# A change to a kernel

A Trainium2 kernel in raw Bass for eight cores. Each change is traced through the code before it is run; then its result is given, and at the end why.

## The inputs

From the reference program:

~~~python
kernel_name = 'mk_audio_tower_d4_tok_audfeat768_r4_a8b6ac'
~~~

The reference program's inputs, by name, type and shape, before any split over the cores:

~~~text
x: float32 [64, 64, 192]
L0_tok_w_down: float32 [192, 96]
L0_tok_b_down: float32 [96]
L0_tok_w_conv: float32 [96, 1, 4]
L0_tok_b_conv: float32 [96]
L0_tok_w_up: float32 [96, 192]
L0_tok_b_up: float32 [192]
L0_attn_in_proj_weight: float32 [576, 192]
L0_attn_in_proj_bias: float32 [576]
L0_attn_logit_scale: float32 [12, 1, 1]
L0_attn_head_scale: float32 [12, 1, 1]
L0_attn_out_w: float32 [192, 192]
L0_attn_out_b: float32 [192]
L0_ffn_gate_w: float32 [192, 8]
L0_ffn_gate_b: float32 [8]
L0_ffn_w1: float32 [8, 192, 768]
L0_ffn_b1: float32 [8, 768]
L0_ffn_w2: float32 [8, 768, 192]
L0_ffn_b2: float32 [8, 192]
L1_attn_qkv_w: float32 [576, 192]
L1_attn_qkv_b: float32 [576]
L1_attn_proj_w: float32 [192, 192]
L1_attn_proj_b: float32 [192]
L1_ffn_Wqk: float32 [192, 384]
L1_ffn_bqk: float32 [384]
L1_ffn_Wv: float32 [3, 192, 64]
L1_ffn_bv: float32 [3, 64]
L1_ffn_conv_w: float32 [64, 1, 3]
L1_ffn_conv_b: float32 [64]
L1_ffn_glob: float32 [4, 64]
L1_ffn_pos_bias: float32 [64, 64]
L1_ffn_Wg1: float32 [192, 32]
L1_ffn_bg1: float32 [32]
L1_ffn_Wg2: float32 [32, 3]
L1_ffn_bg2: float32 [3]
L1_ffn_Wp: float32 [192, 192]
L1_ffn_bp: float32 [192]
L2_attn_W_real: float32 [8, 192, 32]
L2_attn_W_imag: float32 [8, 192, 32]
L2_attn_pw1: float32 [8, 16, 192]
L2_attn_pb1: float32 [8, 16]
L2_attn_pw2: float32 [8, 16]
L2_attn_pb2: float32 [8]
L2_attn_m_real: float32 [8, 64, 32]
L2_attn_m_imag: float32 [8, 64, 32]
L2_attn_values: float32 [8, 64, 192]
L2_attn_gate_w: float32 [8, 1536]
L2_attn_gate_b: float32 [8]
L2_attn_out_w: float32 [192, 192]
L2_attn_out_b: float32 [192]
L2_attn_beta: float32 []
L2_attn_P_real: float32 [32, 32]
L2_attn_P_imag: float32 [32, 32]
L2_attn_C_real: float32 [32, 32]
L2_attn_C_imag: float32 [32, 32]
L2_attn_enc_r_w: float32 [32, 192]
L2_attn_enc_i_w: float32 [32, 192]
L2_attn_r_out_w: float32 [192, 64]
L2_attn_r_out_b: float32 [192]
L2_attn_ew1: float32 [3, 192, 192]
L2_attn_eb1: float32 [3, 192]
L2_attn_eg: float32 [3, 192]
L2_attn_ebt: float32 [3, 192]
L2_attn_ew2: float32 [3, 192, 192]
L2_attn_eb2: float32 [3, 192]
L2_attn_rw1: float32 [16, 192]
L2_attn_rb1: float32 [16]
L2_attn_rw2: float32 [3, 16]
L2_attn_rb2: float32 [3]
L2_ffn_router_w: float32 [8, 192]
L2_ffn_w1: float32 [8, 512, 192]
L2_ffn_w2: float32 [8, 192, 512]
L3_attn_w_qkv: float32 [576, 192]
L3_attn_w_proj: float32 [192, 192]
L3_attn_b_proj: float32 [192]
L3_ffn_router_w: float32 [5, 192]
L3_ffn_router_b: float32 [5]
L3_ffn_gate_w: float32 [5, 192, 256]
L3_ffn_up_w: float32 [5, 192, 256]
L3_ffn_down_w: float32 [5, 256, 192]
~~~

## The kernel

This version passes the check below. Parts that the changes do not touch are left out, as marked.

~~~python
from contextlib import ExitStack
import numpy as np
import concourse.bass as bass
from concourse import mybir
from concourse.alu_op_type import AluOpType as ALU
F32 = mybir.dt.float32
I32 = mybir.dt.int32
ACT = mybir.ActivationFunctionType
AX = mybir.AxisListType
P = 128
D = 192
C = 96
# ... lines 13 to 15 left out
T = TOK // P
CORES = 8
OWN = T // CORES
BANK = 512
# ... lines 20 to 29 left out
        self.sem = ctx.enter_context(nc.semaphore(name))
        self.primed, self.base = primed, 0
    def after(self, n):
        return self.base + self.primed + n
    def room(self, n):
        return self.base + n
    def passed(self, n):
        self.base += n
class Chain:
    def __init__(self, nc, ctx, name):
        self.sem = ctx.enter_context(nc.semaphore(name))
# ... lines 41 to 49 left out
class Core:
    def __init__(self, nc, ctx, dram):
# ... lines 52 to 54 left out
        self.T = T
        self.H = self.keep("residual", [P, T, D])
        self.ident = self.keep("identity", [P, P])
        self.ones = self.keep("ones", [P, P])
# ... lines 59 to 61 left out
        self.ps = ctx.enter_context(nc.psum_tensor("psum", [P, 8, BANK], F32))
# ... lines 63 to 77 left out
    def landing(self, name):
        if name not in self.landings:
            self.landings[name] = Count(self.nc, self.ctx, name)
        return self.landings[name]
# ... lines 82 to 86 left out
    def weights(self, mem, tag, names):
        self.w[tag] = {n: mem.enter_context(self.nc.sbuf_tensor(f"{tag}_{n}", list(self.dram[f"{tag}_{n}"].shape), F32)) for n in names}
        self.parts[tag] = self.landing(f"{tag}_weights_loaded")
# ... lines 90 to 95 left out
def norm_and_project(k, outs, loads, tag):
    nc, ps = k.nc, k.ps
    loaded = k.landing("constants_loaded")
    ones_ready, xn_ready, var_ready, std_ready = (k.count(n) for n in ("ones_ready", "xn_ready", "var_ready", "std_ready"))
    xn_transposed, xt_ready, projected = (k.count(n) for n in ("xn_transposed", "xt_ready", "projected"))
    with ExitStack() as mem:
        XN, XT = k.buffer(mem, "xn_tiles", [P, OWN, D]), k.buffer(mem, "xt_tiles", [P, OWN, NC, P])
        mv, rstd = k.mv[:, 0:OWN, :], k.rstd[:, 0:OWN]
        with nc.Block() as block:
# ... lines 105 to 110 left out
            def _(dve):
# ... lines 112 to 118 left out
                for t in range(OWN):
                    dve.tensor_scalar(XN[:, t, :], k.H[:, t, :], mv[:, t, 0:1], rstd[:, t:t + 1], ALU.subtract,
                                      ALU.mult).then_inc(xn_ready.sem, 1)
            @block.tensor
            def _(pe):
                for t in range(OWN):
                    pe.wait_ge(xn_ready.sem, xn_ready.after(t + 1))
                    for c in range(NC):
                        last = pe.transpose(ps[0:C, t, c * P:(c + 1) * P], XN[:, t, c * C:(c + 1) * C], k.ident[:, :])
# ... lines 128 to 153 left out
class Router:
    def __init__(self, k, L, E, kind, mem, lower=None, top=1, bank=0, own=None):
        self.own = own or k.T
        self.k, self.L, self.E, self.kind, self.lower, self.top, self.bank = k, L, E, kind, lower, top, bank
# ... lines 158 to 168 left out
    def vector(self, dve):
# ... lines 170 to 203 left out
        if kind == "balanced":
            dve.wait_ge(self.load_summed.sem, self.load_summed.after(1))
            dve.tensor_scalar(load_e[:, :], self.k.ps[:, self.bank, 0:E], -1.0, 1.0 - 0.9, ALU.add, ALU.mult).then_inc(self.load_used.sem, 1)
# ... lines 207 to 221 left out
    def tensor(self, pe):
        if self.kind == "balanced":
            pe.wait_ge(self.load_ready.sem, self.load_ready.after(1))
            pe.matmul(self.k.ps[:, self.bank, 0:self.E], self.k.ones[:, :], self.load_e[:, :], start=True,
# ... lines 226 to 232 left out
def experts(k, E, F, xt, w1, w2, W, func, router, tag, w1_up=None):
    nc, ps = k.nc, k.ps
    NF = F // P
    N = min(BANK, k.T * P)
# ... lines 237 to 243 left out
    per_chunk = 1 if w1_up is None else 2
    ring = 4 // per_chunk
    with ExitStack() as mem:
        hid = k.buffer(mem, "hidden", [P, 2, NF, N])
        gate = k.buffer(mem, "gate", [P, 2, N]) if w1_up is not None else None
        with nc.Block() as block:
            @block.tensor
            def _(pe):
                router.tensor(pe)
                for g in range(G):
                    def first(e):
                        for f in range(NF):
                            n = e * NF + f
                            pe.wait_ge(hidden_ready.sem, g * (E * NF) + (hidden_ready.base + hidden_ready.primed - ring + n + 1))
                            for m, w in enumerate((w1,) if w1_up is None else (w1, w1_up)):
# ... lines 259 to 262 left out
                    def second(e):
                        pe.wait_ge(hidden_ready.sem, g * (E * NF) + hidden_ready.after((e + 1) * NF))
                        for j in range(J):
                            if router.kind == "balanced" and e == 0 and 4 + j == router.bank:
# ... lines 267 to 279 left out
            def _(act):
                router.scalar(act)
                for g in range(G):
                    for e in range(E):
                        if w1_up is None:
                            act.wait_ge(expert_out.sem, g * (E * J) + expert_out.room((e + 1) * J))
                        for f in range(NF):
                            n = e * NF + f
                            act.wait_ge(hidden_in.sem, g * (E * NF) + hidden_in.after(n + 1))
                            if w1_up is None:
                                act.activation(hid[:, e % 2, f, :], ps[:, n % ring, 0:N], func).then_inc(hidden_ready.sem, 1)
                            else:
                                act.wait_ge(hidden_ready.sem, g * (E * NF) + (hidden_ready.base + hidden_ready.primed - 2 + n + 1))
                                act.activation(gate[:, n % 2, :], ps[:, (n % ring) * 2, 0:N], func).then_inc(gate_ready.sem, 1)
            @block.vector
            def _(dve):
                router.vector(dve)
                for g in range(G):
                    def up(e):
                        dve.wait_ge(expert_out.sem, g * (E * J) + expert_out.room((e + 1) * J))
                        for f in range(NF):
                            n = e * NF + f
                            dve.wait_ge(gate_ready.sem, g * (E * NF) + gate_ready.after(n + 1))
                            dve.tensor_tensor(hid[:, e % 2, f, :], gate[:, n % 2, :], ps[:, (n % ring) * 2 + 1, 0:N],
                                              ALU.mult).then_inc(hidden_ready.sem, 1)
                    def add(e):
                        for j in range(J):
                            t = g * J + j
                            h = k.H[:, bass.ds(t, 1), :]
                            dve.wait_ge(expert_added.sem, g * (E * J) + expert_added.room(e * J + j + 1))
                            dve.wait_ge(expert_out.sem, g * (E * J) + expert_out.after(e * J + j + 1))
                            dve.scalar_tensor_tensor(h, ps[:, 4 + j, 0:D], W[:, bass.ds(t, 1), e:e + 1], h, ALU.mult,
                                                     ALU.add).then_inc(expert_added.sem, 1)
                    if w1_up is not None:
                        up(0)
                    for e in range(E):
                        if w1_up is not None and e + 1 < E:
                            up(e + 1)
                        add(e)
    hidden_in.passed(G * E * NF)
    hidden_ready.passed(G * E * NF)
    expert_out.passed(G * E * J)
    expert_added.passed(G * E * J)
    if w1_up is not None:
        gate_ready.passed(G * E * NF)
def moe(k, tag, E, F, kind, top, func, gated=False, second=None, alongside=()):
    w = k.w[tag]
    with ExitStack() as mem:
        sb = lambda name, shape: mem.enter_context(k.nc.sbuf_tensor(f"{tag}_{name}", shape, F32))
        xt, W = sb("xt", [P, NC, OWN * P]), sb("weights", [P, k.T, E])
        route_tiles(k, tag, W[:, :, :], xt, alongside)
        chooser = Router(k, W[:, :, :], E, kind, mem, w["lower"], top, bank=7, own=OWN)
        k.T = OWN
        experts(k, E, F, xt, w["w1"], k.w[second or tag]["w2"], W, func, chooser, second or tag, w1_up=w["up"] if gated else None)
        chooser.finished()
def keep_busy(k, pe, bank, times):
    for _ in range(times):
        pe.matmul(k.ps[:, bank, :], k.ident[:, :], k.ident[:, :].unsqueeze(1).broadcast_to([P, BANK // P, P]), start=True, stop=True)
def routed_moe(k, mem, XN, W, w1):
    nc = k.nc
    w = k.w["f0"]
    chooser = Router(k, W[:, :, :], FE, "argmax", mem, w["lower"], 1)
    k.weights(mem, "f0b", ("w2",))
    with nc.Block() as block:
        @block.sync
        def _(sp):
            k.fetch(sp, "f0b")
        @block.vector
        def _(dve):
            chooser.vector(dve)
        @block.scalar
        def _(act):
            chooser.scalar(act)
    chooser.finished()
    owner_no = mem.enter_context(nc.sbuf_tensor("f0_owner_no", [P, SLOTS], I32))
    slot_places(k, mem, W, *(w[n] for n in ("lower", "before", "floors", "slot_no")), k.token_row, owner_no)
    slot_experts(k, mem, XN, k.token_row, owner_no, w1, k.w["f0b"]["w2"])
def slot_places(k, mem, W, lower, before, floors, slot_no, pos, owner_no):
    nc, ps = k.nc, k.ps
    sb = lambda name, shape: mem.enter_context(nc.sbuf_tensor(f"f0_{name}", shape, F32))
    ranks_in = k.count("ranks_in")
    scan = [sb(f"scan{n}", [P, T, FE]) for n in range(2)]
    tot, rank = sb("tile_totals", [P, T, FE]), sb("rank", [P, T, FE])
    full = sb("tile_filled", [P, FE, T])
    slots, starts, ends = sb("slots_of", [P, FE]), sb("starts", [P, FE]), sb("ends", [P, FE])
    prior = sb("prior", [P, FE, FE])
    past, owner = sb("past", [P, SLOTS, FE]), sb("owner", [P, SLOTS])
    pos_f = sb("pos_f", [P, T])
    flat = W[:, :, :].rearrange("p t e -> p (t e)")
    with nc.Block() as block:
        @block.tensor
        def _(pe):
            pe.matmul(ps[:, 0, 0:T * FE], before[:, :], flat, start=True, stop=True)
            pe.matmul(ps[:, 1, 0:T * FE], k.ones[:, :], flat, start=True, stop=True).then_inc(ranks_in.sem, 1)
        @block.vector
        def _(dve):
            link = lambda ins: k.dve(dve, ins)
            k.dve.start()
            dve.wait_ge(ranks_in.sem, ranks_in.after(1))
            link(dve.tensor_copy(tot[:, :, :].rearrange("p t e -> p (t e)"), ps[:, 1, 0:T * FE]))
            now, step, n = tot, 1, 0
            while step < T:
                new = scan[n % 2]
                dve.tensor_copy(new[:, 0:step, :], now[:, 0:step, :])
                link(dve.tensor_tensor(new[:, step:T, :], now[:, step:T, :], now[:, 0:T - step, :], ALU.add))
                now, step, n = new, step * 2, n + 1
            counts = now[:, T - 1, :]
            link(dve.tensor_tensor(full[:, :, :], counts.unsqueeze(2).broadcast_to([P, FE, T]),
                                   floors[:, :].unsqueeze(1).broadcast_to([P, FE, T]), ALU.is_gt))
            link(dve.tensor_reduce(slots[:, :], full[:, :, :], AX.X, ALU.add))
            link(dve.tensor_tensor(prior[:, :, :], lower[:, :].rearrange("p (e j) -> p e j", e=FE),
                                   slots[:, :].unsqueeze(1).broadcast_to([P, FE, FE]), ALU.mult))
            link(dve.tensor_reduce(starts[:, :], prior[:, :, :], AX.X, ALU.add))
            link(dve.tensor_tensor(ends[:, :], starts[:, :], slots[:, :], ALU.add))
            link(dve.tensor_scalar(starts[:, :], starts[:, :], float(P), None, ALU.mult))
            link(dve.tensor_tensor(rank[:, :, :], now[:, :, :], tot[:, :, :], ALU.subtract))
            link(dve.tensor_tensor(rank[:, :, :], rank[:, :, :], ps[:, 0, 0:T * FE].rearrange("p (t e) -> p t e", e=FE), ALU.add))
            link(dve.tensor_tensor(rank[:, :, :], rank[:, :, :], starts[:, :].unsqueeze(1).broadcast_to([P, T, FE]), ALU.add))
            link(dve.tensor_tensor(rank[:, :, :], rank[:, :, :], W[:, :, :], ALU.mult))
            link(dve.tensor_reduce(pos_f[:, :], rank[:, :, :], AX.X, ALU.add))
            link(dve.tensor_copy(pos[:, :], pos_f[:, :]))
            link(dve.tensor_tensor(past[:, :, :], ends[:, :].unsqueeze(1).broadcast_to([P, SLOTS, FE]),
                                   slot_no[:, :].unsqueeze(2).broadcast_to([P, SLOTS, FE]), ALU.is_le))
            link(dve.tensor_reduce(owner[:, :], past[:, :, :], AX.X, ALU.add))
            link(dve.tensor_scalar(owner[:, :], owner[:, :], float(FE - 1), None, ALU.min))
            link(dve.tensor_copy(owner_no[:, :], owner[:, :]))
            k.dve.end()
    ranks_in.passed(1)
def slot_experts(k, mem, XN, pos, owner_no, w1, w2):
    nc, ps, dram = k.nc, k.ps, k.dram
    sb = lambda name, shape: mem.enter_context(nc.sbuf_tensor(f"f0_{name}", shape, F32))
    RING, YRING = 2, 4
    NF = FF // P
    HALF = NF // 2
    CHUNKS = [(0, 2), (2, 7), (7, 15), (15, SLOTS)]
    chunk_of = lambda s: sum(s >= end for _, end in CHUNKS)
    own1, own2 = sb("slot_w1", [P, RING, NC * FF]), sb("slot_w2", [P, RING, NF * D])
    XS, XT = sb("x_sorted", [P, SLOTS, D]), sb("xt_slot", [P, 2, NC, P])
# ... lines 418 to 424 stand in the diff
    x_turned, xt_ready = k.count("x_slot_turned"), k.count("xt_slot_ready")
    hidden_in, gelu_ready = k.count("slot_hidden_in"), k.count("slot_gelu_ready")
    y_in, y_ready = k.count("slot_y_in"), k.count("slot_y_ready")
    y_stored = [k.landing(f"slot_y_stored{n}") for n in range(YRING)]
    with nc.Block() as block:
        @block.gpsimd
# ... lines 431 to 440 stand in the diff
            for s in range(SLOTS):
                sp.wait_ge(y_ready.sem, y_ready.after(s + 1))
                sp.dma_start(dram["routed_y"][s * P:(s + 1) * P, :], Y[:, s % YRING, :]).then_inc(y_stored[s % YRING].sem, 16)
            for n in range(YRING):
                sp.wait_ge(y_stored[n].sem, y_stored[n].after(16 * len(range(n, SLOTS, YRING))))
        @block.tensor
        def _(pe):
            def turn(s):
                n = chunk_of(s)
                pe.wait_ge(x_loaded[n].sem, x_loaded[n].after(16))
                if s >= 2:
                    pe.wait_ge(xt_ready.sem, xt_ready.after(s - 1))
                for c in range(NC):
                    last = pe.transpose(ps[0:C, s % 2, c * P:(c + 1) * P], XS[:, s, c * C:(c + 1) * C], k.ident[:, :])
                last.then_inc(x_turned.sem, 1)
            def first(s):
                pe.wait_ge(xt_ready.sem, xt_ready.after(s + 1))
                pe.wait_ge(w1_copied.sem, w1_copied.after(s + 1))
                if s == 0:
                    pe.wait_ge(ones_ready.sem, ones_ready.after(1))
                if s >= 2:
                    pe.wait_ge(gelu_ready.sem, gelu_ready.after(2 * (s - 1)))
                for f in range(NF):
                    for c in range(NC):
                        last = pe.matmul(ps[:, 2 + 2 * (s % 2) + f // HALF, f % HALF * P:(f % HALF + 1) * P],
                                         w1s[:, s % RING, c, f * P:(f + 1) * P], XT[:, s % 2, c, :], start=(c == 0), stop=(c == NC - 1))
                    if f % HALF == HALF - 1:
                        last.then_inc(hidden_in.sem, 1)
            def second(s):
                pe.wait_ge(w2_copied.sem, w2_copied.after(s + 1))
                if s >= 2:
                    pe.wait_ge(y_ready.sem, y_ready.after(s - 1))
                for f in range(NF):
                    if f % HALF == 0:
                        pe.wait_ge(gelu_ready.sem, gelu_ready.after(2 * s + f // HALF + 1))
# ... lines 476 to 481 stand in the diff
                    turn(s + 1)
                if s < SLOTS:
                    first(s)
                if s >= 1:
                    second(s - 1)
        @block.scalar
        def _(act):
            def spread(s):
                act.wait_ge(x_turned.sem, x_turned.after(s + 1))
                if s >= 2:
                    act.wait_ge(hidden_in.sem, hidden_in.after(2 * (s - 1)))
                act.copy(XT[0:C, s % 2, :, :], ps[0:C, s % 2, 0:NC * P]).then_inc(xt_ready.sem, 1)
            spread(0)
            for s in range(SLOTS):
                if s + 1 < SLOTS:
                    spread(s + 1)
                if s >= 2:
                    act.wait_ge(y_in.sem, y_in.after(s - 1))
                for h in range(2):
                    act.wait_ge(hidden_in.sem, hidden_in.after(2 * s + h + 1))
                    cols = slice(h * HALF * P, (h + 1) * HALF * P)
                    act.activation(hid[:, s % 2, cols], ps[:, 2 + 2 * (s % 2) + h, 0:HALF * P], ACT.Gelu).then_inc(gelu_ready.sem, 1)
        @block.vector
        def _(dve):
            expert = {}
            def copy_w1(s):
                expert[s] = dve.value_load(owner_no[0:1, s:s + 1], min_val=0, max_val=FE - 1)
                if s >= RING:
                    dve.wait_ge(hidden_in.sem, hidden_in.after(2 * (s - RING + 1)))
                dve.tensor_copy(own1[:, s % RING, :], w1[:, bass.ds(expert[s], 1), :]).then_inc(w1_copied.sem, 1)
            def copy_w2(s):
                if s >= RING:
                    dve.wait_ge(y_in.sem, y_in.after(s - RING + 1))
                dve.tensor_copy(own2[:, s % RING, :], w2[:, bass.ds(expert[s], 1), 0:NF * D]).then_inc(w2_copied.sem, 1)
            def add(s):
                if s >= YRING:
                    n = s % YRING
                    dve.wait_ge(y_stored[n].sem, y_stored[n].after(16 * (s // YRING)))
                dve.wait_ge(y_in.sem, y_in.after(s + 1))
                dve.tensor_tensor(Y[:, s % YRING, :], ps[:, 6 + s % 2, 0:D], w2[:, bass.ds(expert[s], 1), NF * D:(NF + 1) * D], ALU.add).then_inc(y_ready.sem, 1)
            dve.memset(XT[C:P, :, :, :], 1.0).then_inc(ones_ready.sem, 1)
            k.arrived(dve, "f0a")
            copy_w1(0)
            copy_w1(1)
            k.arrived(dve, "f0b")
            copy_w2(0)
            copy_w2(1)
            for s in range(SLOTS):
                if s + RING < SLOTS:
                    copy_w1(s + RING)
# ... lines 532 to 538 stand in the diff
        s.passed(16 * len(range(n, SLOTS, YRING)))
    ones_ready.passed(1)
    for s in (x_turned, xt_ready, y_in, y_ready, w1_copied, w2_copied):
        s.passed(SLOTS)
    for s in (hidden_in, gelu_ready):
        s.passed(2 * SLOTS)
def diagonal_blocks(ps, bank, NJ, L, eng_copy, dst_of, blocks):
    for b in blocks:
        rows = slice(b * L, (b + 1) * L)
        src = ps[rows, bank:bank + NJ, 0:3 * P].rearrange("p j (g m) -> p j g m", m=P)[:, :, :, b * L:(b + 1) * L]
        last = eng_copy(dst_of(rows).rearrange("p (j g) m -> p j g m", j=NJ), src)
    return last
def in_turns(k, depth, step, link=None):
    if link:
        link.start()
    for newest in range(k.T + depth - 1):
        tiles = [newest - n for n in range(depth)]
        step(*(n if 0 <= n < k.T else None for n in tiles))
    if link:
        link.end()
class Attention:
    G = 3
    def __init__(self, k, mem, tag, NJ, M, L, values, wo, bo, out_bank=0):
        self.k, self.NJ, self.M, self.L, self.values = k, NJ, M, L, values
        self.wo, self.bo, self.out_bank = wo, bo, out_bank
        sb = lambda name, shape: mem.enter_context(k.nc.sbuf_tensor(f"{tag}_{name}", shape, F32))
        S = self.S = NJ * self.G
        self.SC, self.PT, self.V = sb("scores", [P, 2, S, L]), sb("probs_t", [P, 2, S, P]), sb("values", [P, 2, S * M])
        self.OT, self.stat = sb("out_t", [NJ * M, 2, self.G, P]), sb("row_stat", [P, 2, S])
        self.exped, self.v_staged, self.out_ready = k.count("exped"), k.count("v_staged"), k.count("out_ready")
        self.probs_ready, self.pv_done = k.count("probs_ready", 2), k.count("pv_done", 2)
        self.ot_ready, self.out_added = k.count("ot_ready", 1), k.count("out_added", 1)
    def finished(self):
        for s in (self.exped, self.v_staged, self.probs_ready, self.pv_done, self.ot_ready, self.out_ready, self.out_added):
            s.passed(self.k.T)
    def zero(self, dve):
        self.k.dve.start()
        self.k.dve(dve, dve.memset(self.PT[:, :, :, :], 0.0))
        self.k.dve.end()
    def dve_probs(self, dve, t):
        k, L, sc, st = self.k, self.L, self.SC[:, t % 2, :, :], self.stat[:, t % 2, :]
        dve.wait_ge(self.exped.sem, self.exped.after(t + 1))
        k.dve(dve, dve.tensor_reduce(st, sc, AX.X, ALU.add))
        k.dve(dve, dve.reciprocal(st, st))
        k.dve(dve, dve.tensor_tensor(sc, sc, st.unsqueeze(2).broadcast_to([P, self.S, L]), ALU.mult))
# ... lines 584 to 605 left out
    def pe_project(self, pe, t):
# ... lines 607 to 610 left out
        pe.matmul(dst, k.ones[0:1, :], self.bo[0:1, :], start=True, stop=False)
# ... lines 612 to 653 left out
def note_stats(k, dve, tiles, last=None):
    if last is not None:
# ... lines 656 to 684 left out
class InverseRoots:
    def __init__(self, k, name):
        self.k = k
        self.stats_ready, self.var_ready, self.ready = k.landing(f"{name}_stats_ready"), k.landing(f"{name}_var_ready"), k.landing(f"{name}_rstd_ready")
# ... lines 689 to 707 left out
class CausalValues:
    def __init__(self, k, mem):
        self.k, self.w = k, k.w["f1"]
        sb = lambda name, shape: mem.enter_context(k.nc.sbuf_tensor(f"f1_{name}", shape, F32))
        self.XN, self.xt, self.VG = sb("xn", [P, 2, D]), sb("xt", [P, NC, TOK]), sb("vg", [P, T, D + 32])
        self.W, self.prod = sb("w", [P, T, 3]), sb("prod", [P, 4, 3, 32])
        self.norm = PowerNorm(k, "c")
        self.ones_ready, self.xn_ready = k.landing("ones_row_loaded"), k.count("c_xn_ready")
# ... lines 716 to 718 left out
    def ones(self, sp):
        sp.dma_start(self.xt[C:P, :, :], self.k.dram["ones_row"]).then_inc(self.ones_ready.sem, 16)
    def normalise(self, eng, t):
        if t >= 2:
            eng.wait_ge(self.x_turned.sem, self.x_turned.after(t - 1))
        self.norm.tile(eng, t, self.XN[:, t % 2, :]).then_inc(self.xn_ready.sem, 1)
    def turn(self, pe, t):
# ... lines 726 to 728 left out
        for c in range(NC):
            last = pe.transpose(self.k.ps[0:C, self.TURN_BANK, c * P:(c + 1) * P], self.XN[:, t % 2, c * C:(c + 1) * C], self.k.ident[:, :])
# ... lines 731 to 765 left out
class RoutedTiles:
    TURN_BANK, SCORE_BANK = 4, 6
    def __init__(self, k, mem, XN, W):
        self.k, self.XN, self.W, self.E = k, XN, W, W.shape[2]
# ... lines 770 to 773 left out
    def ones(self, dve):
        dve.memset(self.XR[C:P, :, :, :], 1.0).then_inc(self.ones_ready.sem, 1)
    def normalise(self, eng, t):
        self.norm.tile(eng, t, self.XN[:, t, :]).then_inc(self.xn_ready[t % 2].sem, 1)
    def turn(self, pe, t):
# ... lines 779 to 781 left out
        for c in range(NC):
            last = pe.transpose(self.k.ps[0:C, self.TURN_BANK + t % 2, c * P:(c + 1) * P], self.XN[:, t, c * C:(c + 1) * C], self.k.ident[:, :])
# ... lines 784 to 809 left out
def route_tiles(k, tag, W, xt, alongside=()):
    nc, ps = k.nc, k.ps
    E = W.shape[2]
# ... lines 813 to 816 left out
    with ExitStack() as mem:
# ... lines 818 to 821 left out
        with nc.Block() as block:
# ... lines 823 to 827 left out
            def _(pe):
                def turn(t):
# ... lines 830 to 832 left out
                    for c in range(NC):
                        last = pe.transpose(ps[0:C, t % 2, c * P:(c + 1) * P], normed(t)[:, c * C:(c + 1) * C], k.ident[:, :])
# ... lines 835 to 867 left out
def rotary_attention(k, then):
    nc, ps = k.nc, k.ps
    w = k.w["a1"]
    B = P // 32
    with ExitStack() as mem:
        sb = lambda name, shape: mem.enter_context(nc.sbuf_tensor(f"a1_{name}", shape, F32))
        XN, XT = sb("xn", [P, 2, D]), sb("xt", [P, 2, NC, P])
# ... lines 875 to 881 left out
        taken = [k.landing(f"rows_taken{n}") for n in range(RING_ROWS)]
        rows_added = k.count("a_rows_added")
        zeros_ready, fixed_ready = k.count("a_zeros_ready"), k.count("a_fixed_ready")
# ... lines 885 to 892 left out
        with nc.Block() as block:
            @block.sync
            def _(sp):
                then.ones(sp)
# ... lines 897 to 900 left out
            def _(pool):
                def take(t):
# ... lines 903 to 905 left out
                    pool.indirect_dma_start(out=k.taken[:, n, :], out_offset=None, in_=k.dram["routed_y"],
                                            in_offset=bass.IndirectOffsetOnAxis(ap=k.token_row[:, t:t + 1], axis=0)).then_inc(taken[n].sem, 16)
# ... lines 908 to 912 left out
                def normalise(t):
                    if t >= 2:
                        pool.wait_ge(x_turned.sem, x_turned.after(t - 1))
                    norm.tile(pool, t, XN[:, t % 2, :]).then_inc(xn_ready.sem, 1)
                def rotate(t):
                    pool.wait_ge(turned_in.sem, turned_in.after(t + 1))
                    if t == 0:
                        pool.wait_ge(zeros_ready.sem, zeros_ready.after(1))
# ... lines 921 to 933 left out
            def _(pe):
                def turn(t):
# ... lines 936 to 938 left out
                    for c in range(NC):
                        last = pe.transpose(ps[0:C, 0, c * P:(c + 1) * P], XN[:, t % 2, c * C:(c + 1) * C], k.ident[:, :])
# ... lines 941 to 950 left out
                def scores(t):
# ... lines 952 to 954 left out
                    for h in range(HEADS):
                        for b in range(B):
# ... lines 957 to 976 left out
                keep_busy(k, pe, 3, 12)
                k.arrived(pe, "a1")
                pe.wait_ge(zeros_ready.sem, zeros_ready.after(1))
# ... lines 980 to 983 left out
            def _(act):
# ... lines 985 to 1002 left out
                act.wait_ge(zeros_ready.sem, zeros_ready.after(1))
                act.wait_ge(fixed_ready.sem, fixed_ready.after(1))
                def place(t):
# ... lines 1006 to 1008 left out
                    for b in range(B):
# ... lines 1010 to 1015 left out
            def _(dve):
# ... lines 1017 to 1019 left out
                dve.memset(V[:, :, 0, 16:17], 1.0).then_inc(zeros_ready.sem, 1)
# ... lines 1021 to 1080 left out
        zeros_ready.passed(1)
# ... lines 1082 to 1085 left out
class MemoryFold:
    def __init__(self, k, mem):
# ... lines 1088 to 1092 left out
        self.squared, self.length_ready, self.slots_ready = k.landing("m_slots_squared"), k.landing("m_slot_length_ready"), k.landing("m_slots_ready")
        self.cleared, self.folded, self.turned, self.kept = k.landing("m_cleared"), k.landing("m_folded"), k.landing("m_slots_turned"), k.landing("m_fold_kept")
    VALUES_BANKS, SLOTS_BANKS = (2, 7), (0, 1)
    def square(self, act):
# ... lines 1097 to 1120 left out
    def fold(self, pe):
        k, ps, w = self.k, self.k.ps, self.k.w["a2"]
        k.arrived(pe, "a2")
        for n in range(4):
            bank = self.VALUES_BANKS[n // 2]
            for c in range(NC):
                pe.matmul(ps[:, bank, (n % 2) * D:(n % 2 + 1) * D], w["vt"][:, c, n, :], w["wout"][:, c, :], start=(c == 0), stop=(c == NC - 1))
# ... lines 1128 to 1132 left out
        for bank, name in zip(self.SLOTS_BANKS, ("m1", "m2")):
            for g in range(4):
                last = pe.transpose(ps[:, bank, g * P:(g + 1) * P], w[name][:, g, :, :].rearrange("p a d -> p (a d)"), k.ident[:, :])
        last.then_inc(self.turned.sem, 1)
    def keep(self, act):
        ps = self.k.ps
# ... lines 1139 to 1146 left out
        for n, bank in enumerate(self.SLOTS_BANKS):
            for j in range(2):
                rows = slice(64 * j, 64 * j + 64)
                src = ps[rows, bank, :].rearrange("p (g s) -> p g s", g=4)[:, :, rows]
# ... lines 1151 to 1157 left out
def causal_mixture(k, first, fold, roots):
    nc, ps = k.nc, k.ps
    w = k.w["f1"]
    E, HD, B = 3, 64, P // 32
    with ExitStack() as mem:
# ... lines 1163 to 1177 left out
        with nc.Block() as block:
# ... lines 1179 to 1228 left out
            def _(act):
# ... lines 1230 to 1244 left out
                fold.square(act)
# ... lines 1246 to 1248 left out
            def _(dve):
# ... lines 1250 to 1260 left out
                def shift(t):
# ... lines 1262 to 1265 left out
                    for b in range(B):
# ... lines 1267 to 1281 left out
                def turn_probs(t):
# ... lines 1283 to 1285 left out
                    for b in range(B):
# ... lines 1287 to 1315 left out
def transport_attention(k):
    nc = k.nc
    with ExitStack() as mem:
# ... lines 1319 to 1330 left out
        with nc.Block() as block:
            @block.tensor
            def _(pe):
                def step(new, old):
                    if old is not None:
                        a.pe_project(pe, old)
                    if new is not None:
# ... lines 1338 to 1340 left out
            def _(dve):
                a.zero(dve)
                def step(new, old):
                    if new is not None:
                        a.dve_probs(dve, new)
                    if old is not None:
# ... lines 1347 to 1349 left out
            def _(act):
                def step(new, old):
                    if new is not None:
                        act.wait_ge(a.probs_ready.sem, a.probs_ready.room(new + 1))
                        act.activation(a.SC[:, new % 2, :, :], Z[:, new, :, :], ACT.Exp, scale=0.25).then_inc(a.exped.sem, 1)
                    if old is not None:
# ... lines 1356 to 1362 left out
def transport_kernel(k, mem, Q, K, off):
    nc, ps = k.nc, k.ps
# ... lines 1365 to 1377 left out
    with nc.Block() as block:
        @block.scalar
        def _(act):
# ... lines 1381 to 1383 left out
            def step(new, old):
                if old is not None:
# ... lines 1386 to 1388 left out
                if new is not None:
# ... lines 1390 to 1397 left out
        def _(dve):
# ... lines 1399 to 1406 left out
            def step(new, old):
                if new is not None:
# ... lines 1409 to 1414 left out
                if old is not None:
# ... lines 1416 to 1424 left out
        def _(pe):
            def step(new, old):
                if old is not None:
# ... lines 1428 to 1430 left out
                if new is not None:
# ... lines 1432 to 1434 left out
                    for g in range(3):
                        last = pe.transpose(ps[:, p, g * P:(g + 1) * P], QN[:, p, g * P:(g + 1) * P], k.ident[:, :])
# ... lines 1437 to 1445 left out
    nc, ps = k.nc, k.ps
# ... lines 1447 to 1523 left out
def cosine_attention(k, xt, XF, WF):
    nc, ps = k.nc, k.ps
    w = k.w["a0"]
    L, VT, RAW = 64, 12, 8
    with ExitStack() as mem:
# ... lines 1529 to 1535 left out
        limit_ready, scale_ready, zeros_ready, fixed_ready = k.count("s_limit_ready"), k.count("s_scale_ready"), k.count("s_zeros_ready"), k.count("s_fixed_ready")
# ... lines 1537 to 1545 left out
        with nc.Block() as block:
            @block.gpsimd
            def _(pool):
                pool.memset(QN[:, :, :, :], 0.0)
                pool.memset(V[:, :, :, :, 16:HP], 0.0).then_inc(zeros_ready.sem, 1)
                pool.wait_ge(zeros_ready.sem, zeros_ready.after(1))
                pool.memset(V[0:L, :, :, 0, 16:17], 1.0).then_inc(zeros_ready.sem, 1)
                pool.wait_ge(zeros_ready.sem, zeros_ready.after(2))
# ... lines 1554 to 1565 left out
            def _(pe):
# ... lines 1567 to 1579 left out
                def turn_qn(t):
# ... lines 1581 to 1585 left out
                    for m in range(2):
                        for g in range(3):
                            src = QN[:, t % 2, HEADS * m + 4 * g:HEADS * m + 4 * g + 4, :].rearrange("p h d -> p (h d)")
                            last = pe.transpose(ps[:, 2 + m, g * P:(g + 1) * P], src, k.ident[:, :])
# ... lines 1590 to 1601 left out
                def turn_probs(t):
# ... lines 1603 to 1606 left out
                    for m in range(2):
                        for g in range(3):
                            src = SC[:, t % 3, 6 * m + 2 * g:6 * m + 2 * g + 2, :].rearrange("p h n -> p (h n)")
                            last = pe.transpose(ps[:, 2 + m, g * P:(g + 1) * P], src, k.ident[:, :])
# ... lines 1611 to 1664 left out
            def _(dve):
# ... lines 1666 to 1707 left out
                dve.wait_ge(zeros_ready.sem, zeros_ready.after(2))
# ... lines 1709 to 1715 left out
        zeros_ready.passed(2)
# ... lines 1717 to 1725 left out
        with nc.Block() as block:
# ... lines 1727 to 1739 left out
            def _(dve):
# ... lines 1741 to 1749 left out
                then.ones(dve)
# ... lines 1751 to 1764 left out
def temporal_tokens(k, xt):
    nc, ps = k.nc, k.ps
    FR, B, N = 16, 4, 64
    SPAN = FR * B * N
    H, L = FR // 2, 64
    FRAMES = P * L // TOK
    with ExitStack() as mem:
# ... lines 1772 to 1775 left out
        hd, y, sg = sb("down_out", [C, SPAN]), sb("y", [C, B, H, N]), sb("sigmoid", [C, B, H, N])
        z, zt, XN = sb("z", [P, T, C]), sb("z_t", [C, 2, P]), sb("xn", [P, 4, D])
        scratch = k.dram["scratch"]
        down_loaded, conv_loaded, up_loaded = k.landing("tok_down_loaded"), k.landing("tok_conv_loaded"), k.landing("tok_up_loaded")
        x_loaded = [k.landing(f"x_part_loaded{n}") for n in range(B)]
        z_stored, z_loaded = k.landing("z_stored"), [k.landing(f"z_part_loaded{n}") for n in range(4)]
        cleared, zeros_ready = k.landing("routed_rows_cleared"), k.count("zeros_ready")
        down_in, down_kept = k.count("down_in"), k.count("down_kept")
        conv_ready, sigmoid_ready, z_ready = k.count("conv_ready"), k.count("sigmoid_ready"), k.count("z_ready")
# ... lines 1785 to 1787 left out
        NB = SPAN // BANK // B
        with nc.Block() as block:
            @block.sync
            def _(sp):
                q = SPAN // B
                sp.dma_start(wd[:, :, :], k.dram["tok_down"]).then_inc(down_loaded.sem, 16)
                for n in range(B):
# ... lines 1795 to 1797 left out
                for dst, name in ((k.ident[:, :], "identity"), (wu[:, :], "tok_up"), (bu[:, :], "tok_up_bias")):
                    sp.dma_start(dst, k.dram[name]).then_inc(up_loaded.sem, 16)
                sp.wait_ge(zeros_ready.sem, zeros_ready.after(1))
                sp.dma_start(k.dram["routed_x"].rearrange("(s p) d -> p s d", p=P),
                             zeros[:, :].unsqueeze(1).broadcast_to([P, SLOTS, D])).then_inc(cleared.sem, 16)
                for s in k.all_primed:
                    sp.sem_inc(s.sem, s.primed)
                for n in range(B):
                    sp.wait_ge(z_ready.sem, z_ready.after(n + 1))
                    sp.dma_start(scratch.rearrange("(p b n) -> p b n", p=C, b=B)[:, n, :],
                                 sg[:, n, :, :].rearrange("p f n -> p (f n)")).then_inc(z_stored.sem, 16)
                sp.wait_ge(z_stored.sem, z_stored.after(16 * B))
                for n in range(4):
                    sp.dma_start(z[:, 4 * n:4 * n + 4, :], scratch.rearrange("(t p f) -> p t f", p=P, f=C)[:, 4 * n:4 * n + 4, :]).then_inc(z_loaded[n].sem, 16)
                k.fetch(sp, "a0")
                sp.wait_ge(cleared.sem, cleared.after(16))
                for n in range(4):
                    sp.wait_ge(z_loaded[n].sem, z_loaded[n].after(16))
            @block.gpsimd
            def _(pool):
                def normalise(t):
                    if t >= 4:
                        pool.wait_ge(x_turned.sem, x_turned.after(t - 3))
                    norm.tile(pool, t, XN[:, t % 4, :]).then_inc(xn_ready.sem, 1)
                pool.memset(k.half[:, :], -0.5)
                pool.memset(zeros[:, :], 0.0).then_inc(zeros_ready.sem, 1)
                pool.wait_ge(zeros_ready.sem, zeros_ready.after(1))
                pool.memset(k.ones[:, :], 1.0).then_inc(zeros_ready.sem, 1)
                pool.wait_ge(zeros_ready.sem, zeros_ready.after(2))
                pool.memset(xt[C:P, :, :], 1.0).then_inc(zeros_ready.sem, 1)
                pool.wait_ge(zeros_ready.sem, zeros_ready.after(3))
                in_stages(k, (0, normalise))
            @block.tensor
            def _(pe):
                def turn(t):
                    if t % 4 == 0:
                        pe.wait_ge(z_loaded[t // 4].sem, z_loaded[t // 4].after(16))
                    if t >= 2:
                        pe.wait_ge(zt_ready.sem, zt_ready.after(t - 1))
                    pe.transpose(ps[0:C, t % 2, 0:P], z[:, t, :], k.ident[:, :]).then_inc(z_turned.sem, 1)
                def up(t):
                    pe.wait_ge(zt_ready.sem, zt_ready.after(t + 1))
                    if t >= 2:
                        pe.wait_ge(added.sem, added.after(t - 1))
                    pe.matmul(ps[:, 2 + t % 2, 0:D], zt[:, t % 2, :], wu[:, :], start=True, stop=True).then_inc(up_in.sem, 1)
                def turn_x(t):
                    pe.wait_ge(xn_ready.sem, xn_ready.after(t + 1))
                    if t >= 2:
                        pe.wait_ge(xt_ready.sem, xt_ready.after(t - 1))
                    for c in range(NC):
                        last = pe.transpose(ps[0:C, 4 + t % 2, c * P:(c + 1) * P], XN[:, t % 4, c * C:(c + 1) * C], k.ident[:, :])
                    last.then_inc(x_turned.sem, 1)
                pe.wait_ge(down_loaded.sem, down_loaded.after(16))
                for b in range(B * NB):
                    if b % NB == 0:
                        pe.wait_ge(x_loaded[b // NB].sem, x_loaded[b // NB].after(16))
                    if b >= 4:
                        pe.wait_ge(down_kept.sem, down_kept.after(b - 3))
                    for c in range(NC):
                        r = C + 1 - c
                        last = pe.matmul(ps[0:C, b % 4, :], wd[0:r, c, :], xf[0:r, c, b * BANK:(b + 1) * BANK], start=(c == 0), stop=(c == NC - 1))
# ... lines 1859 to 1864 stand in the diff
                def gate(n):
                    act.wait_ge(conv_ready.sem, conv_ready.after(n + 1))
                    act.activation(sg[:, n, :, :], y[:, n, :, :], ACT.Sigmoid, scale=1.702).then_inc(sigmoid_ready.sem, 1)
                for b in range(B * NB):
                    act.wait_ge(down_in.sem, down_in.after(b + 1))
                    act.copy(hd[:, b * BANK:(b + 1) * BANK], ps[0:C, b % 4, :]).then_inc(down_kept.sem, 1)
                    if b % NB == NB - 1 and b > NB:
                        gate(b // NB - 1)
                gate(B - 1)
                def spread_z(t):
                    act.wait_ge(z_turned.sem, z_turned.after(t + 1))
                    if t >= 2:
                        act.wait_ge(up_in.sem, up_in.after(t - 1))
                    act.copy(zt[:, t % 2, :], ps[0:C, t % 2, 0:P]).then_inc(zt_ready.sem, 1)
                def spread_x(t):
                    act.wait_ge(x_turned.sem, x_turned.after(t + 1))
                    for c in range(NC):
                        dst = xt[0:C, c, :].rearrange("p (n l) -> p l n", l=L)[:, FRAMES * t:FRAMES * (t + 1), :]
                        last = act.copy(dst, ps[0:C, 4 + t % 2, c * P:(c + 1) * P].rearrange("p (l n) -> p l n", l=FRAMES))
                    last.then_inc(xt_ready.sem, 1)
                in_stages(k, (0, spread_z), (2, by_fours(lambda g: norm.root(act, g))), (7, spread_x))
            @block.vector
            def _(dve):
                link = lambda ins: k.dve(dve, ins)
                def convolve(n):
                    dve.wait_ge(down_kept.sem, down_kept.after(NB * n + NB))
                    x = hd[:, n * FR * N:(n + 1) * FR * N].rearrange("p (n t) -> p t n", t=FR)
                    out = lambda a, b: y[:, n, a:b, :]
                    link(dve.tensor_scalar(out(0, H), x[:, 0:FR:2, :], conv[:, 1:2], conv[:, 4:5], ALU.mult, ALU.add))
                    link(dve.scalar_tensor_tensor(out(0, H), x[:, 1:FR:2, :], conv[:, 2:3], out(0, H), ALU.mult, ALU.add))
                    link(dve.scalar_tensor_tensor(out(1, H), x[:, 1:FR - 2:2, :], conv[:, 0:1], out(1, H), ALU.mult, ALU.add))
                    dve.scalar_tensor_tensor(out(0, H - 1), x[:, 2:FR:2, :], conv[:, 3:4], out(0, H - 1), ALU.mult, ALU.add).then_inc(conv_ready.sem, 1)
                def multiply(n):
                    dve.wait_ge(sigmoid_ready.sem, sigmoid_ready.after(n + 1))
                    s = sg[:, n, :, :]
                    dve.tensor_tensor(s, s, y[:, n, :, :], ALU.mult).then_inc(z_ready.sem, 1)
                def add(t):
                    dve.wait_ge(up_in.sem, up_in.after(t + 1))
                    dve.tensor_tensor(k.H[:, t, :], ps[:, 2 + t % 2, 0:D], bu[:, :], ALU.add).then_inc(added.sem, 1)
                    dve.wait_ge(added.sem, added.after(t + 1))
                    last = note_stats(k, dve, [t])
                    if t % 4 == 3:
                        k.dve(dve, last)
                        norm.variance(dve, t // 4)
                dve.wait_ge(conv_loaded.sem, conv_loaded.after(16))
                k.dve.start()
                for n in range(B):
# ... lines 1912 to 1914 left out
                multiply(B - 1)
# ... lines 1916 to 1922 left out
        z_stored.passed(16 * B)
        zeros_ready.passed(3)
        for s in (conv_ready, sigmoid_ready, z_ready):
            s.passed(B)
        for s in (down_in, down_kept):
            s.passed(B * NB)
# ... lines 1929 to 1945 left out
def memory_read(k, mem, H1, p_tok, fold, roots):
    nc, ps = k.nc, k.ps
# ... lines 1948 to 1975 left out
    with nc.Block() as block:
# ... lines 1977 to 1997 left out
        def _(pe):
            def turn(t):
# ... lines 2000 to 2002 left out
                for c in range(NC):
                    last = pe.transpose(ps[0:C, 0, c * P:(c + 1) * P], H1[:, t, c * C:(c + 1) * C], k.ident[:, :])
# ... lines 2005 to 2035 left out
            def turn(t, bank, src, turned):
                for c in range(4):
                    last = pe.transpose(ps[:, bank, c * P:(c + 1) * P], flat(src)[:, c * P:(c + 1) * P], k.ident[:, :])
# ... lines 2039 to 2067 left out
        def _(act):
# ... lines 2069 to 2083 left out
            def square(t):
# ... lines 2085 to 2105 left out
            in_stages(k, (0, parts), (3, spread_attn), (1, square), (3, exps), (4, spread_gated))
# ... lines 2107 to 2178 left out
def reasoning(k, mem, H1, H2, p_tok):
    nc, ps = k.nc, k.ps
# ... lines 2181 to 2193 left out
    ab_ready, folded, z_ready = k.count("r_ab_ready"), k.count("r_folded"), k.count("r_z_ready")
# ... lines 2195 to 2206 left out
    with nc.Block() as block:
        @block.tensor
        def _(pe):
            def turn(t):
                if t >= 1:
                    pe.wait_ge(ht_ready.sem, ht_ready.after(t))
                for c in range(NC):
                    last = pe.transpose(ps[0:C, 0, c * P:(c + 1) * P], H1[:, t, c * C:(c + 1) * C], k.ident[:, :])
                last.then_inc(h_turned.sem, 1)
            def couple(t):
# ... lines 2217 to 2222 left out
                if t == 0:
                    pe.wait_ge(z_ready.sem, z_ready.after(1))
# ... lines 2225 to 2229 left out
            def turn_feats(g):
# ... lines 2231 to 2233 left out
                for t in range(NT):
                    last = pe.transpose(ps[0:K + 1, 6, t * P:(t + 1) * P], F[:, NT * g + t, :], k.ident[:, :])
# ... lines 2236 to 2254 left out
        def _(act):
# ... lines 2256 to 2275 left out
            act.copy(ENC[0:C, :, K:3 * K], ps[0:C, 6, 0:2 * P]).then_inc(z_ready.sem, 1)
# ... lines 2277 to 2374 left out
    for s in (sigmoid_ready, norm2_ready, norm_ready, ab_ready, folded, z_ready, qe_ready, q_in, rest_ready):
# ... lines 2376 to 2382 left out
def routed_experts(k, mem, H2):
    nc, ps = k.nc, k.ps
# ... lines 2385 to 2401 left out
    with nc.Block() as block:
        @block.tensor
        def _(pe):
            def turn(t):
                if t >= 1:
                    pe.wait_ge(ht_ready.sem, ht_ready.after(t))
                for c in range(NC):
                    last = pe.transpose(ps[0:C, 0, c * P:(c + 1) * P], H2[:, t, c * C:(c + 1) * C], k.ident[:, :])
                last.then_inc(h_turned.sem, 1)
            def first(t):
# ... lines 2412 to 2415 left out
                for bank, cols in ((b, slice(0, cut)), (b + 1, slice(cut, W1 + NR))):
                    for c in range(NC):
                        last = pe.matmul(ps[:, bank, 0:cols.stop - cols.start], HT[:, t % 2, c, :], w["w1"][:, c, cols],
                                         start=(c == 0), stop=(c == NC - 1))
                last.then_inc(x_in.sem, 1)
            def turn_weighed(t):
# ... lines 2422 to 2425 left out
                for c in range(2 * KE):
                    pe.transpose(ps[0:C, b + c // 4, (c % 4) * P:(c % 4 + 1) * P], G[:, t % 2, c * C:(c + 1) * C], k.ident[:, :])
                pe.transpose(ps[0:KE, b + 1, 3 * P:4 * P], rg[:, t, :], k.ident[:, :]).then_inc(turned.sem, 1)
# ... lines 2429 to 2573 left out
def finish(k, out):
    stored = k.landing("output_stored")
# ... lines 2576 to 2580 left out
def build(nc, dram, out):
    with ExitStack() as ctx:
# ... lines 2583 to 2586 left out
        k.token_row, k.taken = ctx.enter_context(nc.sbuf_tensor("token_row", [P, T], I32)), k.keep("taken_rows", [P, RING_ROWS, D])
        with ExitStack() as routed:
            XF, WF = (routed.enter_context(nc.sbuf_tensor(f"f0_{n}", [P, T, width], F32)) for n, width in (("xn", D), ("chosen", FE)))
            k.weights(routed, "f0a", ("w1",))
            with ExitStack() as mem:
                k.weights(mem, "a0", ("w", "wo", "log_scale", "head_scale"))
                xt = mem.enter_context(nc.sbuf_tensor("a0_xt", [P, NC, TOK], F32))
# ... lines 2594 to 2623 left out
def by_chunk(w, bias=None, height=P):
# ... lines 2625 to 2627 left out
    if bias is not None:
# ... lines 2629 to 2637 left out
def expert_rows(w):
    E, F, _ = w.shape
    return w.reshape(E, F // P, P, D).transpose(2, 0, 1, 3)
def expert_chunks(w, bias=None):
    return np.stack([by_chunk(w[e], None if bias is None else bias[e]) for e in range(w.shape[0])], 1)
def head_rows(w, bias=None):
    n = w.shape[1]
    a = pad_heads(w.T).T.reshape(3, P, n).transpose(1, 0, 2)
    if bias is not None:
        a[16, 0] = bias
    return a
def layouts(i):
    a = {"identity": np.eye(P, dtype=np.float32), "ones_row": np.ones((P - C, NC, TOK), np.float32)}
    for tag, E in (("f0", 8), ("f1", 3), ("f2", 8), ("f3", 5)):
        a[f"{tag}_lower"] = rows(np.tril(np.ones((E, E), np.float32), -1).reshape(E * E))
# ... lines 2653 to 2659 left out
    a["f0_before"] = np.triu(np.ones((P, P), np.float32), 1)
# ... lines 2661 to 2763 left out
~~~

## The check

Each version is built for the chip and then run in the instruction-level simulator with its race detector on. The run must end, and the outputs must be finite and agree with the reference within bounds. A version can fail by a data race, a semaphore race, a deadlock, NaN or inf, wrong values, a read of memory that it has not written, or a refusal by the build. The simulator fills memory that was never written with NaN and refuses most reads of bytes that still belong to an earlier tile.

## Change 1, to the kernel above

~~~diff
--- before.py
+++ after.py
@@ -418,7 +418,7 @@
     hid, Y = sb("hidden", [P, 2, NF * P]), sb("y", [P, YRING, D])
     w1s = own1[:, :, :].rearrange("p r (c f) -> p r c f", c=NC)
     w2s = own2[:, :, :].rearrange("p r (f d) -> p r f d", f=NF)
-    scattered = k.landing("tokens_scattered")
+    most_scattered, scattered = k.landing("most_tokens_scattered"), k.landing("tokens_scattered")
     x_loaded = [k.landing(f"x_slots_loaded{n}") for n in range(len(CHUNKS))]
     ones_ready = k.count("ones_row_ready")
     w1_copied, w2_copied = k.count("slot_w1_copied"), k.count("slot_w2_copied")
@@ -431,10 +431,11 @@
         def _(pool):
             for t in range(T):
                 pool.indirect_dma_start(out=dram["routed_x"], out_offset=bass.IndirectOffsetOnAxis(ap=pos[:, t:t + 1], axis=0),
-                                        in_=XN[:, t, :], in_offset=None).then_inc(scattered.sem, 16)
+                                        in_=XN[:, t, :], in_offset=None).then_inc((most_scattered if t < T - 4 else scattered).sem, 16)
         @block.sync
         def _(sp):
-            sp.wait_ge(scattered.sem, scattered.after(16 * T))
+            sp.wait_ge(most_scattered.sem, most_scattered.after(16 * (T - 4)))
+            sp.wait_ge(scattered.sem, scattered.after(16 * 4))
             rows = dram["routed_x"].rearrange("(s p) d -> p s d", p=P)
             for n, (a, b) in enumerate(CHUNKS):
                 sp.dma_start(XS[:, a:b, :], rows[:, a:b, :]).then_inc(x_loaded[n].sem, 16)
@@ -476,6 +477,8 @@
                     last = pe.matmul(ps[:, 6 + s % 2, 0:D], hid[:, s % 2, f * P:(f + 1) * P], w2s[:, s % RING, f, :],
                                      start=(f == 0), stop=(f == NF - 1))
                 last.then_inc(y_in.sem, 1)
+            pe.wait_ge(most_scattered.sem, most_scattered.after(16 * (T - 4)))
+            keep_busy(k, pe, 7, 7)
             turn(0)
             for s in range(SLOTS + 1):
                 if s + 1 < SLOTS:
@@ -532,7 +535,8 @@
                 add(s)
                 if s + RING < SLOTS:
                     copy_w2(s + RING)
-    scattered.passed(16 * T)
+    most_scattered.passed(16 * (T - 4))
+    scattered.passed(16 * 4)
     for s in x_loaded:
         s.passed(16)
     for n, s in enumerate(y_stored):
@@ -1859,6 +1863,8 @@
                     last.then_inc(down_in.sem, 1)
                 pe.wait_ge(down_kept.sem, down_kept.after(B * NB))
                 pe.wait_ge(up_loaded.sem, up_loaded.after(48))
+                pe.wait_ge(z_ready.sem, z_ready.after(B))
+                keep_busy(k, pe, 7, 5)
                 in_stages(k, (0, turn), (1, up), (7, turn_x))
             @block.scalar
             def _(act):
~~~

### Trace

1. The diff, hunk by hunk.
 - Hunk 1: one landing becomes two, `most_scattered` (a new semaphore "most_tokens_scattered") and `scattered`.
 - Hunk 2: the `T` scatters on gpsimd increment `most_scattered` for `t < T - 4`, else `scattered`; sync waits for both.
 - Hunk 3: PE in `slot_experts` waits on `most_scattered`, then issues 7 matmuls into PSUM bank 7 before `turn(0)`.
 - Hunk 4: `passed` for both landings.
 - Hunk 5: PE in `temporal_tokens` waits on `z_ready`, then issues 5 matmuls into bank 7 before `in_stages`.

2. Value of T. The line defining `TOK` is left out, but `z` has T tiles and is loaded as `z[:, 4 * n:4 * n + 4, :]` for n in 0..3, so T = 16. T - 4 = 12. Tiles 0..11 give 12 * 16 = 192 on `most_scattered`; tiles 12..15 give 4 * 16 = 64 on `scattered`. The waits ask for `16 * (T - 4)` = 192 and `16 * 4` = 64. The counts agree with the increments.

3. Can a wait pass before its data has landed? The DMA page of the Trainium skill warns that several DMAs sharing one semaphore can fill a partial count, so that an intermediate value proves nothing about any one DMA. First trip: t = 0 adds 16 to `most_scattered`. Middle: t = 11 adds the last 16, total 192. Last: t = 15 brings `scattered` to 64. Both waits ask for everything that is ever added to their semaphore, so each passes only when every contributing engine has posted. Sync issues both waits before the first `sp.dma_start(XS[:, a:b, :], rows[:, a:b, :])`, so all 16 scatters are ordered before the reads of `routed_x`. No read of a half-scattered table follows.

4. Is the extra reader of `most_scattered` on PE a hazard? Nothing clears the semaphore; `passed` only moves a Python base. Two engines waiting for the same final value do not disturb each other. `most_scattered.passed(192)` and `scattered.passed(64)` equal the increments, so any later use of either name would start from the right base. The new name is bound in the enclosing function, so the `pool`, `sp` and `pe` closures see it.

5. Could PE's wait in `slot_experts` close a cycle? The scatters need `pos` and `XN`, written in earlier blocks; gpsimd in this block issues the scatters with no printed wait. DVE's waits on PE (`hidden_in`, `y_in`) and ACT's `spread(0)` wait on `x_turned` come after PE starts, and gpsimd waits for none of them. `turn(0)` already needed `x_loaded[0]`, which sync posts only after all scatters, so the new wait is weaker than one that follows directly. No cycle.

6. Bank 7 in `slot_experts`. Banks in the block: `turn` uses 0 and 1, `first` uses 2..5 (`2 + 2 * (s % 2) + f // HALF`), `second` uses 6 and 7. Seven matmuls write the whole of bank 7, with `start=True, stop=True`. Then `second(1)` writes `ps[:, 7, 0:D]` with `start=(f == 0)`. Both are PE writes, and the tensor engine page states that matmuls start and complete in program order. The first reader is `add(1)`, behind `y_in.after(2)`, incremented by the last matmul of `second(1)`. So the DVE read comes after all seven dummies. The `start` of `second(1)` clears the bank's bits and overwrites, so the dummy sums do not leak into y.

7. Might an earlier reader of bank 7 still be running? Before this block, `slot_places` touches banks 0 and 1 in printed lines, and the `Router` in `routed_moe` takes the default bank 0. Bank 7 readers in `cosine_attention` lie in left-out lines. Between them and here stand the blocks of `routed_moe` and `slot_places`. PE's new wait also depends on the scatters, which read `pos`, written by the DVE chain in `slot_places`; that chain reads the chooser's weights. That is a data dependence alone: no printed wait ties the earlier DVE reads to PE. ACT is not tied by printed waits either, and Block's exit behaviour is not printed; separate blocks with `passed` bookkeeping point to work that is finished by then.

8. Operands of `keep_busy`: stationary `k.ident[:, :]`, moving `ident` broadcast to [128, 4, 128] = 512 columns, output `ps[:, 7, :]` = 512 fp32 = one 2 KiB bank. Within the bank limit and the 128x512 moving limit. `BANK // P` = 4. `ident` is SBUF float32 on both sides. Legal.

9. Is `ident` loaded at the new place in `temporal_tokens`? Sync issues three DMAs, identity among them, each adding 16 to `up_loaded`. PE's line just before is `pe.wait_ge(up_loaded.sem, up_loaded.after(48))`, the full 48. That closes the read of `ident`.

10. The new wait on `z_ready.after(B)`, B = 4. `multiply(n)` increments `z_ready` by one; `multiply(B - 1)` is printed after the loop over n, part of which is left out. Sync itself waits for `z_ready.after(n + 1)` up to n = 3, so 4 increments exist. Who do they need? `multiply` waits on `sigmoid_ready`, from ACT's `gate(n)`; `gate` waits on `conv_ready`, from DVE `convolve`, which waits on `down_kept`. ACT's `gate(B - 1)` precedes `in_stages` on ACT. `down_kept` comes from copies of PE's down matmuls, all issued before this point, and PE has just waited for `down_kept.after(B * NB)`. None of these needs a PE instruction after the wait. `turn(0)` in any case waits on `z_loaded[0]`, which sync issues after `z_stored`, after `z_ready` 4. The wait is implied by one that follows, so no hang. `z_ready.passed(B)` stands unchanged.

11. Bank 7 in `temporal_tokens`: down matmuls use `b % 4` (0..3), `turn` 0 and 1, `up` 2 and 3, `turn_x` 4 and 5. Printed lines leave 6 and 7 free. The dummies write finite 0/1 values and nobody printed reads them. `norm` methods are left out; their printed calls take DVE and ACT on statistics and show no PSUM operand. Later users of bank 7, for instance `MemoryFold` values, start with `start=(c == 0)`, so the residue is overwritten.

12. Resources. One semaphore is added out of the 256 on the core, of which some are reserved; the total cannot be formed because many lines are left out. No SBUF or PSUM allocation is added.

13. Weighing. No disagreement of counts, no cycle and no read of dummy data was found. The riskiest new access is the early write of bank 7 in `slot_experts`; its later side is closed by `dve.wait_ge(y_in.sem, y_in.after(s + 1))` and PE order. The remaining doubts are the unseen bank 7 readers in earlier blocks and the semaphore total. The forecast is that the version will pass.

Verdict before the run: it passes the check (chance of passing: 91 in 100).

### Result

The version passed the check. It also gave the right result on a Trainium2 chip.

## Why change 1 passed

A near version failed with a semaphore race:

~~~text
SemaphoreRace: PE (I-3180) waits for semaphore $164 tokens_scattered >= 192, which can be met by Pool (I-3074) (incremented it to 16), Pool (I-3077) (incremented it to 32), Pool (I-3080) (incremented it to 48), Pool (I-3083) (incremented it to 64), Pool (I-3086) (incremented it to 80), Pool (I-3089) (incremented it to 96), Pool (I-3092) (incremented it to 112), Pool (I-3095) (incremented it to 128), Pool (I-3098) (incremented it to 144), Pool (I-3101) (incremented it to 160), Pool (I-3104) (incremented it to 176), Pool (I-3107) (incremented it to 192) and also by Pool (I-3086) (incremented it to 80), Pool (I-3089) (incremented it to 96), Pool (I-3092) (incremented it to 112), Pool (I-3095) ( [cut]
~~~

From that version to this one (the hunks that bear on the fault; 2 others are left out):

~~~diff
--- before.py
+++ after.py
@@ -420,5 +419,5 @@
     w1s = own1[:, :, :].rearrange("p r (c f) -> p r c f", c=NC)
     w2s = own2[:, :, :].rearrange("p r (f d) -> p r f d", f=NF)
-    scattered = k.landing("tokens_scattered")
+    most_scattered, scattered = k.landing("most_tokens_scattered"), k.landing("tokens_scattered")
     x_loaded = [k.landing(f"x_slots_loaded{n}") for n in range(len(CHUNKS))]
     ones_ready = k.count("ones_row_ready")
@@ -433,8 +432,9 @@
             for t in range(T):
                 pool.indirect_dma_start(out=dram["routed_x"], out_offset=bass.IndirectOffsetOnAxis(ap=pos[:, t:t + 1], axis=0),
-                                        in_=XN[:, t, :], in_offset=None).then_inc(scattered.sem, 16)
+                                        in_=XN[:, t, :], in_offset=None).then_inc((most_scattered if t < T - 4 else scattered).sem, 16)
         @block.sync
         def _(sp):
-            sp.wait_ge(scattered.sem, scattered.after(16 * T))
+            sp.wait_ge(most_scattered.sem, most_scattered.after(16 * (T - 4)))
+            sp.wait_ge(scattered.sem, scattered.after(16 * 4))
             rows = dram["routed_x"].rearrange("(s p) d -> p s d", p=P)
             for n, (a, b) in enumerate(CHUNKS):
@@ -478,5 +478,5 @@
                                      start=(f == 0), stop=(f == NF - 1))
                 last.then_inc(y_in.sem, 1)
-            pe.wait_ge(scattered.sem, scattered.after(16 * (T - 4)))
+            pe.wait_ge(most_scattered.sem, most_scattered.after(16 * (T - 4)))
             keep_busy(k, pe, 7, 7)
             turn(0)
@@ -536,5 +536,6 @@
                 if s + RING < SLOTS:
                     copy_w2(s + RING)
-    scattered.passed(16 * T)
+    most_scattered.passed(16 * (T - 4))
+    scattered.passed(16 * 4)
     for s in x_loaded:
         s.passed(16)
~~~

The version holds because every wait on the scatters now asks for all that its semaphore ever receives. The riskiest place was the new PE wait before `keep_busy(k, pe, 7, 7)`, which wants to start when 12 of 16 scatters are done.

In the near version all 16 scatters added 16 to `tokens_scattered`, 256 in all, while PE waited with `scattered.after(16 * (T - 4))`, 192. The message shows that 192 can be met by one run of Pool increments starting at I-3074 and "also by" another that names I-3086 onward; the rest is cut.

The rule comes from the message, and the DMA page supports it: DMAs with no wait between them finish independently, so an intermediate value does not say which data has landed.

The line `(most_scattered if t < T - 4 else scattered).sem` gives tiles 0 to 11 their own 192 and tiles 12 to 15 their own 64. Sync waits for both totals before it reads `routed_x`, and both `passed` calls match. The later side of bank 7 in `slot_experts` is closed by PE program order and by `dve.wait_ge(y_in.sem, y_in.after(s + 1))`.

The trace in hindsight. Step 3 decided it: 192 and 64 are each the whole total of one semaphore. Step 11 is incomplete where it says that the printed `norm` calls take DVE and ACT: `norm.tile(pool, t, XN[:, t % 4, :])` runs on gpsimd, which cannot access PSUM, so its conclusion about bank 7 stands. Step 7 rested on left-out lines: "Bank 7 readers in `cosine_attention`" is a guess, and ACT's order after earlier blocks was inferred from `passed` bookkeeping. Step 11 also left `norm` unseen, and step 12 could form no semaphore total. The pass settles these for the simulator and the build, and the right result on the chip agrees for that run.

To carry over. When a new wait asks for only part of what several DMAs add to one semaphore, check whether other completions can meet that count. If they can, either order them after the wait or after the counted completions, or give the early group its own semaphore, with every wait and `passed` total recounted.
